# A change to a kernel

A Trainium2 kernel in raw Bass. Each change is traced through the code before it is run; then its result is given, and at the end why.

## The inputs

From the reference program:

~~~python
kernel_name = 'mk_flamingo_gated_d1_seqx_r4_7100e9'
~~~

The reference program's inputs, by name, type and shape:

~~~text
x: float32 [32, 112, 256]
ctx_1024: float32 [32, 375, 256]
g_xattn: float32 [1]
g_ffn: float32 [1]
L0_xattn_wq: float32 [256, 256]
L0_xattn_bq: float32 [256]
L0_xattn_wk: float32 [256, 256]
L0_xattn_bk: float32 [256]
L0_xattn_wv: float32 [256, 256]
L0_xattn_bv: float32 [256]
L0_xattn_wo: float32 [256, 256]
L0_xattn_bo: float32 [256]
L0_ffn_router_w: float32 [256, 8]
L0_ffn_w1: float32 [256, 1024]
L0_ffn_b1: float32 [1024]
L0_ffn_w2: float32 [1024, 256]
L0_ffn_b2: float32 [256]
~~~

## The kernel

This version passes the check below. Parts that the changes do not touch are left out, as marked.

~~~python
from contextlib import ExitStack
import concourse.bass as bass
from concourse import mybir
F32 = mybir.dt.float32
F32R = mybir.dt.float32r
ALU = mybir.AluOpType
ACT = mybir.ActivationFunctionType
AX = mybir.AxisListType
NB, SQ, D = 32, 112, 256
SK = 375
SKP = SK + 1
NH, DH = 16, 16
NPAIR = NH // 2
FF, NE = 1024, 8
GB = 2
NG = NB // GB
TOK = GB * SQ
DC = D // 128
FC = FF // 128
KC, KN = 3, SK // 3
SCALE = float(DH) ** -0.5
EPS = 1e-5
LAG = 4
LAST_PAIR = NB - GB
RING = 4
VW = DH + 1
HR = 3
W_PART = 512
def stages(text):
    out = []
    for word in text.split():
        word, _, late = word.replace("-", "+-").partition("+")
        name, _, i = word.partition(".")
        out.append((name, int(i or 0), int(late or 0)))
    return out
ORDER = [stages(text) for text in (
    """st.5+1 dh.0+2 s.11+1 n2+1 dn.0+2 st.6+1 wo+1 x2n+2 st.7+1 s.12+1 st.8+1 dh.1+2 st.9+1 dn.1+2 kd.0+1
       x2t s.13+1 st.10+1 s.14+1 kd.1+1 ql+1 k.0 k.1 s.15+1 st.11+1 lo.0 rt pv.0+1 pv.1+1 xn rx rw.0 rw.1
       pv.2+1 mt cl+1 pv.3+1 rw.2 rw.3 s.0 up.0 m s.1 up.1 s.2 up.2 lo.1 s.3 au+1 up.3 s.4 up.4 lo.2 s.5
       kd.0 up.5 s.6 lo.3 lo.4 up.6 s.7 xl n1 ct s.8 up.7 s.9 v.2+1 ct-1 st.0 s.10 st.1 kd.1 s.11 rw.4 v.0
       s.12 lo.5 xt s.13 v.1 cl st.2 s.14 st.3 v.2 lo.6 rw.5 st.4 s.15 ol+1 rw.6 q.0 st.5 s.0-1 st.6 q.1""",
    """mt st.7+1 s.1 st.8+1 s.2 k.0 st.9+1 st.10+1 s.3 k.1 st.11+1 pv.0+1 pv.1+1 pv.2+1 l1-1 pv.3+1 m s.4
       au+1 rw.7+1 s.5 st.0 v.0 n2+1 s.6 st.1 s.7 v.1 st.2 st.3 s.8 s.9 n1 wo+1 st.4 s.10 qs+1 lo.7+1 xb+2""")]
SPECIAL = {k: stages(text) for k, text in (
    (-3, """"""),
    (-2, """zp zq zr ld.3 zi wk ld.2 zh cx wq l1 xn tg ld.1 wv k.0 k.1 xt ct v.0 bo ka.0 ld.0 l1-2 q.0 ld.5 q.1
       xn-2 xt-2 ld.4 ld.6 v.1 w.0 v.2"""),
    (-1, """k.0 l1-3 ct v.0 wl xn-3 lw.0 k.1 q.0-1"""),
    (0, """s.0 s.1 cl+3 q.1 s.2 zy v.1+1 s.3 s.4 s.5 on+1 s.6 v.2+1 s.7 s.8 k.0 s.9 s.10 k.1 s.11 ld.7 qs+2 v.0
       s.12 ct xl s.13 v.1 w.1 s.14 s.15 kd.1+2 ql+1 v.2 cl+2 s.0-1"""),
    (1, """mt zo s.1 s.2 kd.0+2 v.0 zv s.3 s.4 v.1 kd.1+2 ct s.5 xt-1 s.6 st.0 xb+2 on+1 st.1 s.7 cl+2 wr k.0
       st.2 s.8 qs+1 lw.1 s.9 st.3 k.1 st.4 kd.0+1 s.10 q.0-1 cl+1 st.5 s.11 m q.1-1 s.12 st.6 w.2 lw.2 pv.0
       ct-1 s.13 st.7 s.14 st.8 s.15 v.2"""),
    (2, """mt pv.1+1 on+1 s.0 s.1 pv.2+1 s.2 s.3 st.9+1 st.10+1 s.4 s.5 kd.1+2 ql+1 st.11+1 s.6 cl+1 st.0 s.7
       st.1 s.8 st.2 s.9 pv.3+1 w.3 au+1 s.10 s.11 st.3 v.0 s.12 st.4 s.13 v.1 st.5 s.14 st.6 s.15 k.0 w.4
       s.0-1"""),
    (3, """mt kd.1+2 s.1 m+1 st.7+1 k.1+1 lw.3 st.8+1 v.2+1 st.9+1 kd.0+2 s.2 s.3 n1+1 xl+1 pv.0+1 st.10+1
       st.11+1 s.4 pv.1+1 w.5 st.0 st.1 s.5 s.6 pv.2+1 pv.3+1 n2+1 ct au+1 lw.4 st.2 s.7 s.8 k.0 st.3 st.4
       cl+1 on+1 n1 k.1 st.5 w.6 s.9 s.10 st.6 pv.0 qs+1 wo+1 s.11 n2 m lw.5 v.0 wo st.7 s.12 st.8 pv.1 s.13
       st.9 x2n+1 v.1 s.14 kd.0+1 s.15 st.10 kd.1+1 lw.6 v.2 st.11 x2t-1 s.0-1 pv.2 pv.3 w.7"""),
    (4, """mt lo.0 l1 s.1 up.0 s.2 up.1 rt lo.1 lo.2 ql+1 s.3 up.2 au+1 s.4 up.3 lo.3 up.4 s.5 s.6 k.0 lo.4 k.1
       s.7 s.8 lw.7 kd.0+1 n1 up.5 up.6 ct s.9 up.7 kd.1+1 s.10 v.0 st.0 xn s.11 st.1 n2 s.12 v.1 st.2 lo.5
       s.13 rx st.3 s.14 xt xb+3 st.4 xl pv.0 m s.15 st.5 st.6 s.0-1 q.0 q.1 lo.6"""),
    (5, """mt cl+2 st.7+1 s.1 st.8+1 k.0 s.2 rw.0+1 lo.7+1 st.9+1 st.10+1 rw.1+1 l1-1 rw.2+1 rw.3+1 k.1 s.3 ct
       st.11+1 kd.0+1 kd.1+1 cl+1 pv.1+1 pv.2+1 pv.3+1 s.4 au+1 v.2+1 s.5 st.0 st.1 s.6 v.0 m s.7 st.2 s.8
       st.3 rw.4+1 wo+1 st.4 qs+1 n1 rw.5+1 rw.6+1 s.9 xb+2 v.1 rw.7+1 s.10"""),
# ... lines 67 to 76 left out
FIRST, LAST = -3, NB + LAG - 1
BATCH = {"k": 2, "v": 2, "q": GB, "wo": -2, "up": -LAG, "dh": -LAG, "dn": -LAG}
def order_of(k):
    return SPECIAL.get(k, ORDER[k % GB])
# ... lines 81 to 95 left out
BANKS = bank_plan()
class At:
    def __init__(self, it, k):
        self.it, self.k = it, k
        self.j = k % GB
        self.ring = k % RING
        self.par = k % 2
        self.gpar = (k // GB) % 2
        self.gquad = (k // GB) % 4
        self.order = order_of(k)
        self.exists = not isinstance(it, int) or 0 <= k < NB
    def shift(self, d):
        return At(self.it, self.k + d)
    def count(self, per, off=0):
        return self.it * (8 * per) + self.k * per + off
    def group(self, per=1, off=0):
        return self.it * (8 // GB * per) + (self.k // GB) * per + off
def past(value):
    return not isinstance(value, int) or value > 0
def held(engine, passed, *waits):
    for s, v in waits:
        if past(v):
            engine.wait_ge(s, v)
            engine.sem_inc(passed, 1)
def build(nc, x, ctxT, g_xattn, g_ffn, wq, bq, wk, bk, wv, bv, wo, bo, wr, w1, b1, w2, b2, out):
    with ExitStack() as ctx:
        def sb(name, shape, dt=F32):
            return ctx.enter_context(nc.sbuf_tensor(name, shape, dt))
        def ps(name):
            return ctx.enter_context(nc.psum_tensor(name, [128, 512], F32))
        def sem(name):
            return ctx.enter_context(nc.semaphore(name))
        WQ = [sb("WQ_HI", [128, DC, D], F32R), sb("WQ_LO", [128, DC, D], F32R)]
        WK = [sb("WK_HI", [128, DC, D], F32R), sb("WK_LO", [128, DC, D], F32R)]
        WV = [sb("WV_HI", [128, DC, D], F32R), sb("WV_LO", [128, DC, D], F32R)]
        WO = sb("WO", [128, DC, D])
        WR = sb("WR", [128, DC, NE])
# ... lines 133 to 135 left out
        BQ = sb("BQ", [128, DC])
        BK = sb("BK", [128, DC])
        B1 = sb("B1", [128, FC])
        BV = sb("BV", [KN, D])
        BO = sb("BO", [SQ, D])
        B2 = sb("B2", [SQ, D])
        GATE = sb("GATE", [128, 2])
        TG = sb("TG", [128, 2])
        IDENT = sb("IDENT", [128, 128])
        MHALF = sb("MHALF", [SQ, GB])
        X = sb("X", [SQ, 4, GB, D])
        CTRAW = sb("CTRAW", [128, DC, SK])
        CT = [sb("CT_HI", [128, 2, DC, SKP], F32R), sb("CT_LO", [128, 2, DC, SKP], F32R)]
# ... lines 149 to 152 left out
        XN = sb("XN", [SQ, GB, D])
        XT = [sb("XT_HI", [128, DC, TOK], F32R), sb("XT_LO", [128, DC, TOK], F32R)]
        QHI = sb("QHI", [128, DC, TOK], F32R)
        QLO = sb("QLO", [128, DC, TOK], F32R)
        QS = sb("QS", [128, 2, 2, NPAIR, TOK], F32R)
        KHI = sb("KHI", [128, DC, SKP], F32R)
        KLO = sb("KLO", [128, DC, SKP], F32R)
        KS = sb("KS", [128, RING, NPAIR, SKP], F32R)
        VA = sb("VA", [KN, RING, KC, NH, VW])
        NEGM = sb("NEGM", [SQ, 2, NH])
        MHI = sb("MHI", [NH, SQ], F32R)
        MLO = sb("MLO", [NH, SQ], F32R)
        PROBS = sb("PROBS", [128, KC * NH * SQ])
        AU = sb("AU", [128, 4 * SQ])
        RINV = sb("RINV", [SQ, 4, 4])
        AN = sb("AN", [SQ, 4, 4, DH])
        ANT = sb("ANT", [128, DC, SQ])
# ... lines 170 to 174 left out
        HG = sb("HG", [128, HR, TOK])
        HT = [sb("HT_HI", [128, FC, TOK], F32R), sb("HT_LO", [128, FC, TOK], F32R)]
        LG = sb("LG", [SQ, GB, NE])
        SORTED = sb("SORTED", [SQ, GB, NE])
        DIFF = sb("DIFF", [SQ, GB, NE])
        ER = sb("ER", [SQ, GB, NE])
        ZR = sb("ZR", [SQ, 4, GB])
        PR = sb("PR", [SQ, GB, 2])
        WN = sb("WN", [SQ, GB, 2])
        WS = sb("WS", [SQ, GB])
        WT = sb("WT", [SQ, GB])
        QD = nc.dram_tensor("q_parts", (2, 2, 64, DC * TOK), F32, kind="Internal").ap()
        S_BANK = [ps("S0"), ps("S1")]
        T_BANK = [ps("T0"), ps("T1")]
        P_BANK = [ps("P0"), ps("P1")]
        OT = ps("OT")
        TR = ps("TR")
        sp_passed = sem("sp_passed")
# ... lines 193 to 196 left out
        wq_loaded = sem("wq_loaded")
        w_loaded = sem("w_loaded")
# ... lines 199 to 202 left out
        w_split = sem("w_split")
        bias_loaded = sem("bias_loaded")
        proj_loaded = sem("proj_loaded")
        rest_loaded = sem("rest_loaded")
        x_loaded = [sem("x_loaded0"), sem("x_loaded1")]
        ct_loaded = sem("ct_loaded")
        ct_hi_done = sem("ct_hi_done")
        ct_lo_done = sem("ct_lo_done")
        pads_zeroed = sem("pads_zeroed")
        qs_low_zeroed = sem("qs_low_zeroed")
        qs_high_zeroed = sem("qs_high_zeroed")
# ... lines 214 to 217 left out
        ones_done = sem("ones_done")
        tanh_done = sem("tanh_done")
        bo_done = sem("bo_done")
        ident_done = sem("ident_done")
# ... lines 222 to 231 left out
        qhi_done = sem("qhi_done")
        qlo_done = sem("qlo_done")
        qs_loaded = sem("qs_loaded")
# ... lines 235 to 239 left out
        qhi_stored = sem("qhi_stored")
        qlo_stored = sem("qlo_stored")
        v_ready = sem("v_ready")
        v_done = sem("v_done")
# ... lines 244 to 251 left out
        pv_done = sem("pv_done")
# ... lines 253 to 257 left out
        ant_done = sem("ant_done")
        wo_ready = sem("wo_ready")
# ... lines 260 to 289 left out
        QS_LOADS = 3 * 2
        N_PROJ = 1 + 2
        N_REST = 1 + 2 + 1 + 4
        TURNED = TR[:, 0:DC * TOK].rearrange("p (c n) -> p c n", c=DC)
        B2W = XN[:, 0, :]
        PT = PROBS[:, :].rearrange("p (k n) -> p k n", k=KC)
        def raw(first, chunks, width):
            return PROBS[:, first:first + chunks * width].rearrange("p (c n) -> p c n", c=chunks)
        THIRD = NH * SQ
        WK_IN, WV_IN, WQ_IN = raw(0, DC, D), raw(THIRD, DC, D), raw(2 * THIRD, DC, D)
        W_IN = HG[:, :, :].rearrange("p r n -> p (r n)")[:, 0:W_PART]
        def w_part(i):
            if i < 4:
                c, n = i % 2, slice(W_PART * (i // 2), W_PART * (i // 2 + 1))
                return w1[c * 128:(c + 1) * 128, n], W_IN, W1[0][:, c, n], W1[1][:, c, n]
            c = slice(2 * (i - 4), 2 * (i - 3))
            return (w2[c.start * 128:c.stop * 128].rearrange("(c p) n -> p c n", p=128),
                    W_IN.rearrange("p (c n) -> p c n", c=2), W2[0][:, c, :], W2[1][:, c, :])
        def head(h):
            return 2 * NPAIR // DC * (h // 2 % DC) + 2 * (h // 2 // DC) + h % 2
        def move_k(engine, b, high):
            for p in (0, 2, 1, 3):
                slots = KS[32 if high else 0:96 if high else 32, b.ring, DC * p:DC * (p + 1), :]
                part = (KHI if high else KLO)[32 * p:32 * p + 32, :, :].rearrange("p c n -> p (c n)").bitcast(F32)
                if high:
                    part = part.unsqueeze(1).to_broadcast([32, 2, DC * SKP])
                engine.dma_start(slots.rearrange("p c n -> p (c n)").bitcast(F32),
                                 part).then_inc(khi_moved if high else klo_moved, 16)
        SPLIT = {"wk": (WK_IN, WK, wk_loaded, wk_split), "wq": (WQ_IN, WQ, wq_loaded, wq_split),
                 "wv": (WV_IN, WV, wv_loaded, wv_split)}
        LOW_ON_DVE = ("wk", "wq")
        block = ctx.enter_context(nc.Block())
        def run(engine, step):
            for k in range(FIRST, LAST + 1):
                step(At(0, k))
        @block.sync
        def _(sp):
            def load(dst, src, loaded):
                sp.dma_start(dst, src).then_inc(loaded, 16)
            def at(first, n):
                return slice(first, first + n) if isinstance(first, int) else bass.ds(sp.snap(first), n)
            def stack_q(g):
                for hh in range(2):
                    for first, step, part in ((DH * hh, 1, 0), (32 + 2 * DH * hh, 2, 0), (33 + 2 * DH * hh, 2, 1)):
                        sp.dma_start(QS[first:first + step * DH:step, g.gpar, hh, :, :].rearrange(
                                         "r (p c) n -> r p (c n)", c=DC).bitcast(F32),
                                     QD[part, hh].rearrange("(p r) n -> r p n", p=4)).then_inc(qs_loaded, 16)
            def step(now):
                for op, i, late in now.order:
# ... lines 339 to 341 left out
                    if op == "ld":
                        if i == 0:
                            load(X[:, 0, :, :], x[0:GB].rearrange("j q d -> q j d"), x_loaded[0])
                        if i == 1:
                            load(WQ_IN, wq.rearrange("(c p) n -> p c n", p=128), wq_loaded)
# ... lines 347 to 355 left out
                        if i == 6:
                            load(BV[:, :], bv.partition_broadcast(KN), proj_loaded)
# ... lines 358 to 361 left out
                    if op == "lw":
                        src, raw_in, _, _ = w_part(i)
                        if i:
                            sp.wait_ge(w_split, 2 * i)
                        load(raw_in, src, w_loaded)
                    if op == "wl":
# ... lines 368 to 371 left out
                        for i in range(2):
                            for c in range(DC):
                                load(WO[64 * i + 32 * c:64 * i + 32 * c + 32, :, :],
                                     wo[128 * c + 32 * i:128 * c + 32 * i + 96].rearrange("(k r) n -> r k n", r=32)[:, 0:3:2, :],
                                     rest_loaded)
# ... lines 377 to 382 left out
                    if op == "ql" and nxt.exists:
# ... lines 384 to 390 left out
                        stack_q(nxt)
# ... lines 392 to 399 left out
                    if op == "qs" and ng.exists:
                        held(sp, sp_passed, (qs_loaded, ng.group(QS_LOADS * 16)), (qhi_done, ng.group(DC, DC)))
                        for hh in range(2):
                            sp.dma_start(QD[0, hh], QHI[64 * hh:64 * hh + 64, :, :].rearrange(
                                "p c n -> p (c n)").bitcast(F32)).then_inc(qhi_stored, 16)
                        held(sp, sp_passed, (qlo_done, ng.group(DC, DC)))
                        for hh in range(2):
                            sp.dma_start(QD[1, hh], QLO[64 * hh:64 * hh + 64, :, :].rearrange(
                                "p c n -> p (c n)").bitcast(F32)).then_inc(qlo_stored, 16)
# ... lines 409 to 419 left out
        def _(pool):
            latest = [(ident_done, 2)]
            def rstd(mv, ve, res, ve_sem, res_sem, n):
                pool.tensor_scalar(ve[:, :], mv[:, :, 1], EPS, None, ALU.add).then_inc(ve_sem, 1)
                pool.wait_ge(ve_sem, n)
                pool.tensor_tensor(res[:, :], ve[:, :], MHALF[:, :], ALU.pow).then_inc(res_sem, 1)
                latest[0] = (res_sem, n)
            def step(now):
                for op, i, late in now.order:
# ... lines 429 to 452 left out
                    if op == "w":
# ... lines 454 to 457 left out
                    if op == "bo":
                        pool.wait_ge(tanh_done, 1)
                        pool.wait_ge(rest_loaded, 16 * N_REST)
# ... lines 461 to 463 left out
                    if op == "ct" and b.shift(3).exists:
# ... lines 465 to 467 left out
                        pool.tensor_copy(CT[0][:, n3.par, :, 0:SK], CTRAW[:, :, :]).then_inc(ct_hi_done, 1)
# ... lines 469 to 472 left out
                    if op == "on":
                        slot = b.k + 1
                        pool.wait_ge(*latest[0])
                        pool.memset(KS[96:98, slot, :, :].bitcast(F32), 1.0).then_inc(ones_done, 1)
                        pool.wait_ge(ones_done, slot + 1)
# ... lines 478 to 511 left out
        def _(act):
            def step(now):
                for stage in now.order:
# ... lines 515 to 527 left out
                    if op == "ka":
                        act.wait_ge(khi_done if i == 0 else klo_done, nn.count(2, 2))
                        move_k(act, nn, i == 0)
                    if op == "cx":
                        act.wait_ge(ct_loaded, 16)
                        act.activation(CT[0][:, 0, :, 0:SK], CTRAW[:, :, :], ACT.Copy).then_inc(ct_hi_done, 1)
                    if op == "tg":
# ... lines 535 to 572 left out
                    if op == "au" and prv.exists:
                        act.wait_ge(pv_done, prv.count(4, 4))
                        if past(prv.count(1)):
                            act.wait_ge(ot_turned, prv.count(1))
                        act.activation(AU[:, :], OT[:, 0:4 * SQ], ACT.Copy).then_inc(au_done, 1)
                    if op == "n2" and pp2.exists:
                        act.wait_ge(an_turned, pp2.count(1, 1))
                        if past(pp2.count(1)):
                            act.wait_ge(wo_ready, pp2.count(1))
                        act.activation(ANT[:, :, :], TR[:, 0:DC * SQ].rearrange("p (c q) -> p c q", c=DC),
                                       ACT.Copy).then_inc(ant_done, 1)
# ... lines 584 to 603 left out
        def _(dve):
            def step(now):
                for stage in now.order:
# ... lines 607 to 616 left out
                    if op == "zo":
# ... lines 618 to 629 left out
                    if op == "wr":
# ... lines 631 to 666 left out
                    if op == "v" and nn.exists:
                        dve.wait_ge(v_ready, nn.count(3, i + 1))
                        if i == 0 and past(nn.count(4, -12)):
                            dve.wait_ge(pv_done, nn.count(4, -12))
                        dve.tensor_tensor(VA[:, nn.ring, i, :, 0:DH],
                                          bank[0:KN, 0:D].rearrange("p (h d) -> p h d", h=NH),
                                          BV[:, :].rearrange("p (h d) -> p h d", h=NH), ALU.add).then_inc(v_done, 1)
# ... lines 674 to 782 left out
        def _(pe):
            last = {0: [], 1: [], "TR": []}
            def take(bank, read_sem, value):
                for s, n in last[bank]:
                    pe.wait_ge(s, n)
                last[bank] = [(read_sem, value)]
            def exact(out, lhs, rhs, chunks=range(DC), first=0, last=DC - 1):
                for c in chunks:
                    for n, (a, w) in enumerate(((0, 0), (0, 1), (1, 0))):
                        mm = pe.matmul(out, lhs(a, c), rhs(w, c), start=(c == first and n == 0),
                                       stop=(c == last and n == 2))
                return mm
            def step(now):
                for stage in now.order:
# ... lines 797 to 801 left out
                    if op == "mt" and prv.exists:
# ... lines 803 to 819 left out
                    if op == "st" and prv.exists:
                        pp, k = i // KC, i % KC
                        if i == 0:
                            if prv.k < RING:
                                pe.wait_ge(ones_done, prv.k + 1)
# ... lines 825 to 834 left out
                    if op == "pv" and prv.exists:
# ... lines 836 to 843 left out
                        for k in range(KC):
                            for j in range(4):
                                h = 4 * i + j
                                mm = pe.matmul(OT[32 * j:32 * j + VW, i * SQ:(i + 1) * SQ],
                                               VA[:, prv.ring, k, head(h), :], PT[0:KN, k, h * SQ:(h + 1) * SQ],
                                               start=(k == 0), stop=(k == KC - 1))
                        mm.then_inc(pv_done, 1)
                    if op == "n1" and pp2.exists:
                        take("TR", an_done, pp2.count(1, 1))
                        pe.wait_ge(au_done, pp2.count(1, 1))
                        for s in range(4):
                            mm = pe.transpose(TR[0:SQ, s * 128:(s + 1) * 128], AU[:, s * SQ:(s + 1) * SQ],
                                              IDENT[:, :])
                        mm.then_inc(ot_turned, 1)
                    if op == "n2" and pp2.exists:
                        take("TR", ant_done, pp2.count(1, 1))
# ... lines 860 to 865 left out
                    if op == "wo" and pp2.exists:
                        take(p, x1_done, pp2.count(1, 1))
                        pe.wait_ge(ant_done, pp2.count(1, 1))
                        if pp2.k == 0:
                            pe.wait_ge(rest_loaded, 16 * N_REST)
                        for c in range(DC):
                            mm = pe.matmul(P_BANK[p][0:SQ, 0:D], ANT[:, c, :], WO[:, c, :],
                                           start=(c == 0), stop=(c == DC - 1))
                        mm.then_inc(wo_ready, 1)
# ... lines 875 to 954 left out
def kernel(**inputs):
# ... lines 956 to 958 left out
    def columns(v):
        return np.ascontiguousarray(np.reshape(v, (-1, 128)).T)
    def heads_apart(w):
        return np.ascontiguousarray(w.reshape(-1, DC, 4, 2, DH).transpose(0, 1, 3, 2, 4).reshape(w.shape))
# ... lines 963 to 984 left out
    aps = {n: nc.dram_tensor(f"in_{n}", v.shape, mybir.dt.from_np(v.dtype), kind="ExternalInput").ap()
           for n, v in laid.items()}
    out = nc.dram_tensor("out_y", (NB, SQ, D), F32, kind="ExternalOutput").ap()
# ... lines 988 to 991 left out
~~~

## The check

Each version is built for the chip and then run in the instruction-level simulator with its race detector on. The run must end, and the outputs must be finite and agree with the reference within bounds. A version can fail by a data race, a semaphore race, a deadlock, NaN or inf, wrong values, a read of memory that it has not written, or a refusal by the build. The simulator fills memory that was never written with NaN and refuses most reads of bytes that still belong to an earlier tile.

## Change 1, to the kernel above

~~~diff
--- before.py
+++ after.py
@@ -23,8 +23,11 @@
 LAG = 4
 LAST_PAIR = NB - GB
 RING = 4
+VRING = 3
 VW = DH + 1
+AUP = 3 * 32 + VW
 HR = 3
+HOT = 6
 W_PART = 512
 def stages(text):
     out = []
@@ -36,34 +39,34 @@
 ORDER = [stages(text) for text in (
     """st.5+1 dh.0+2 s.11+1 n2+1 dn.0+2 st.6+1 wo+1 x2n+2 st.7+1 s.12+1 st.8+1 dh.1+2 st.9+1 dn.1+2 kd.0+1
        x2t s.13+1 st.10+1 s.14+1 kd.1+1 ql+1 k.0 k.1 s.15+1 st.11+1 lo.0 rt pv.0+1 pv.1+1 xn rx rw.0 rw.1
-       pv.2+1 mt cl+1 pv.3+1 rw.2 rw.3 s.0 up.0 m s.1 up.1 s.2 up.2 lo.1 s.3 au+1 up.3 s.4 up.4 lo.2 s.5
-       kd.0 up.5 s.6 lo.3 lo.4 up.6 s.7 xl n1 ct s.8 up.7 s.9 v.2+1 ct-1 st.0 s.10 st.1 kd.1 s.11 rw.4 v.0
-       s.12 lo.5 xt s.13 v.1 cl st.2 s.14 st.3 v.2 lo.6 rw.5 st.4 s.15 ol+1 rw.6 q.0 st.5 s.0-1 st.6 q.1""",
+       pv.2+1 mt cl+1 pv.3+1 rw.2 rw.3 s.0 v.0+1 up.0 m s.1 v.1+1 up.1 s.2 up.2 lo.1 s.3 au+1 up.3 s.4 up.4 lo.2 s.5
+       kd.0 up.5 s.6 lo.3 lo.4 up.6 s.7 xl n1 s.8 up.7 s.9 v.2+1 ct st.0 s.10 st.1 kd.1 s.11 rw.4
+       s.12 lo.5 xt s.13 st.2 s.14 st.3 lo.6 rw.5 st.4 s.15 ol+1 rw.6 q.0 st.5 s.0-1 st.6 q.1""",
     """mt st.7+1 s.1 st.8+1 s.2 k.0 st.9+1 st.10+1 s.3 k.1 st.11+1 pv.0+1 pv.1+1 pv.2+1 l1-1 pv.3+1 m s.4
-       au+1 rw.7+1 s.5 st.0 v.0 n2+1 s.6 st.1 s.7 v.1 st.2 st.3 s.8 s.9 n1 wo+1 st.4 s.10 qs+1 lo.7+1 xb+2""")]
+       au+1 rw.7+1 s.5 st.0 v.0+1 n2+1 s.6 st.1 s.7 v.1+1 v.2+1 ct cl+1 st.2 st.3 s.8 s.9 n1 wo+1 st.4 s.10 qs+1 lo.7+1 xb+2""")]
 SPECIAL = {k: stages(text) for k, text in (
     (-3, """"""),
-    (-2, """zp zq zr ld.3 zi wk ld.2 zh cx wq l1 xn tg ld.1 wv k.0 k.1 xt ct v.0 bo ka.0 ld.0 l1-2 q.0 ld.5 q.1
-       xn-2 xt-2 ld.4 ld.6 v.1 w.0 v.2"""),
-    (-1, """k.0 l1-3 ct v.0 wl xn-3 lw.0 k.1 q.0-1"""),
-    (0, """s.0 s.1 cl+3 q.1 s.2 zy v.1+1 s.3 s.4 s.5 on+1 s.6 v.2+1 s.7 s.8 k.0 s.9 s.10 k.1 s.11 ld.7 qs+2 v.0
-       s.12 ct xl s.13 v.1 w.1 s.14 s.15 kd.1+2 ql+1 v.2 cl+2 s.0-1"""),
-    (1, """mt zo s.1 s.2 kd.0+2 v.0 zv s.3 s.4 v.1 kd.1+2 ct s.5 xt-1 s.6 st.0 xb+2 on+1 st.1 s.7 cl+2 wr k.0
-       st.2 s.8 qs+1 lw.1 s.9 st.3 k.1 st.4 kd.0+1 s.10 q.0-1 cl+1 st.5 s.11 m q.1-1 s.12 st.6 w.2 lw.2 pv.0
-       ct-1 s.13 st.7 s.14 st.8 s.15 v.2"""),
-    (2, """mt pv.1+1 on+1 s.0 s.1 pv.2+1 s.2 s.3 st.9+1 st.10+1 s.4 s.5 kd.1+2 ql+1 st.11+1 s.6 cl+1 st.0 s.7
-       st.1 s.8 st.2 s.9 pv.3+1 w.3 au+1 s.10 s.11 st.3 v.0 s.12 st.4 s.13 v.1 st.5 s.14 st.6 s.15 k.0 w.4
+    (-2, """la.0 la.1 zi zp zq ld.3 ld.2 ld.5 ld.4 hot.0 hot.1 hot.2 hot.3 on wk zh l1 zr cx cl+1 ld.7 wq hot.4 xn k.0
+       k.1 xt wv v.0 ka.0 q.0 q.1 qa qs kd.1 hot.5 cy ct v.1 v.2 ql-1 qb l1-2 xn-2 xt-2 cl xl-2 ld.6 tg"""),
+    (-1, """k.0 l1-3 v.0 xn-3 k.1 kd.0 kd.1 ct v.1 wl lw.0 v.2 q.0-1"""),
+    (0, """s.0 s.1 q.1 s.2 zy s.3 s.4 s.5 s.6 s.7 s.8 k.0 s.9 s.10 k.1 s.11 cl+1 qs v.0
+       s.12 ct lw.1 s.13 v.1 s.14 s.15 v.2 s.0-1"""),
+    (1, """mt zo s.1 s.2  zv ww bv bw bs bo w.0 s.3 s.4  ct s.5 xt-1 s.6 st.0 xb+2 st.1 s.7 wr k.0
+       st.2 s.8 s.9 st.3 k.1 st.4 kd.0+1 kd.1+1 s.10 q.0-1 cl+1 st.5 s.11 m q.1-1 s.12 st.6 pv.0
+       s.13 st.7 s.14 st.8 s.15 """),
+    (2, """mt kd.0+1 kd.1+1 m pv.1+1 s.0 s.1 pv.2+1 s.2 s.3 st.9+1 st.10+1 s.4 s.5 ql+1 st.11+1 s.6 cl+1 st.0 s.7
+       st.1 s.8 st.2 s.9 pv.3+1 v.0+1 v.1+1 v.2+1 au+1 s.10 s.11 st.3  s.12 st.4 s.13  st.5 s.14 st.6 s.15 k.0 lw.2 w.1 ct lw.3 w.2 lw.4 w.3
        s.0-1"""),
-    (3, """mt kd.1+2 s.1 m+1 st.7+1 k.1+1 lw.3 st.8+1 v.2+1 st.9+1 kd.0+2 s.2 s.3 n1+1 xl+1 pv.0+1 st.10+1
-       st.11+1 s.4 pv.1+1 w.5 st.0 st.1 s.5 s.6 pv.2+1 pv.3+1 n2+1 ct au+1 lw.4 st.2 s.7 s.8 k.0 st.3 st.4
-       cl+1 on+1 n1 k.1 st.5 w.6 s.9 s.10 st.6 pv.0 qs+1 wo+1 s.11 n2 m lw.5 v.0 wo st.7 s.12 st.8 pv.1 s.13
-       st.9 x2n+1 v.1 s.14 kd.0+1 s.15 st.10 kd.1+1 lw.6 v.2 st.11 x2t-1 s.0-1 pv.2 pv.3 w.7"""),
-    (4, """mt lo.0 l1 s.1 up.0 s.2 up.1 rt lo.1 lo.2 ql+1 s.3 up.2 au+1 s.4 up.3 lo.3 up.4 s.5 s.6 k.0 lo.4 k.1
-       s.7 s.8 lw.7 kd.0+1 n1 up.5 up.6 ct s.9 up.7 kd.1+1 s.10 v.0 st.0 xn s.11 st.1 n2 s.12 v.1 st.2 lo.5
-       s.13 rx st.3 s.14 xt xb+3 st.4 xl pv.0 m s.15 st.5 st.6 s.0-1 q.0 q.1 lo.6"""),
-    (5, """mt cl+2 st.7+1 s.1 st.8+1 k.0 s.2 rw.0+1 lo.7+1 st.9+1 st.10+1 rw.1+1 l1-1 rw.2+1 rw.3+1 k.1 s.3 ct
-       st.11+1 kd.0+1 kd.1+1 cl+1 pv.1+1 pv.2+1 pv.3+1 s.4 au+1 v.2+1 s.5 st.0 st.1 s.6 v.0 m s.7 st.2 s.8
-       st.3 rw.4+1 wo+1 st.4 qs+1 n1 rw.5+1 rw.6+1 s.9 xb+2 v.1 rw.7+1 s.10"""),
+    (3, """mt m s.1 st.7+1 k.1+1 st.8+1  st.9+1 s.2 s.3 n1+1 xl+1 pv.0+1 st.10+1
+       st.11+1 s.4 pv.1+1 lw.5 w.4 st.0 st.1 s.5 s.6 pv.2+1 pv.3+1 v.0+1 v.1+1 v.2+1 n2+1 ct au+1 lw.6 w.5 st.2 s.7 s.8 k.0 st.3 st.4
+       cl+1 n1 k.1 st.5 lw.7 w.6 s.9 s.10 st.6 pv.0 qs+1 wo+1 s.11 n2 wo st.7 s.12 st.8 pv.1 s.13
+       st.9 x2n+1  s.14 kd.0+1 s.15 st.10 kd.1+1 lw.8 w.7 st.11 x2t-1 s.0-1 pv.2 pv.3"""),
+    (4, """mt m v.0+1 v.1+1 v.2+1 lo.0 l1 s.1 up.0 s.2 up.1 rt lo.1 lo.2 ql+1 s.3 up.2 au+1 s.4 up.3 lo.3 up.4 s.5 s.6 k.0 lo.4 k.1
+       s.7 s.8 kd.0+1 n1 up.5 up.6 ct s.9 up.7 kd.1+1 s.10  st.0 xn s.11 st.1 n2 s.12  st.2 lo.5
+       s.13 rx st.3 s.14 xt xb+3 st.4 xl pv.0 s.15 st.5 st.6 s.0-1 q.0 q.1 lo.6"""),
+    (5, """mt m cl+2 st.7+1 s.1 st.8+1 k.0 s.2 rw.0+1 lo.7+1 st.9+1 st.10+1 rw.1+1 l1-1 rw.2+1 rw.3+1 k.1 s.3 ct
+       st.11+1 kd.0+1 kd.1+1 cl+1 pv.1+1 pv.2+1 pv.3+1 v.0+1 v.1+1 v.2+1 s.4 au+1  s.5 st.0 st.1 s.6  s.7 st.2 s.8
+       st.3 rw.4+1 wo+1 st.4 qs+1 n1 rw.5+1 rw.6+1 s.9 xb+2  rw.7+1 s.10"""),
     (32, """st.5+1 s.11+1 n2+1 pv.0+1 st.6+1 s.12+1 st.7+1 s.13+1 wo+1 s.14+1 st.8+1 st.9+1 s.15+1 x2n+2 dh.0+2
        mt pv.1+1 pv.2+1 x2t st.10+1 st.11+1 dn.0+2 rt st.0 st.1 rx dh.1+2 st.2 rw.0 rw.1 rw.2 rw.3 st.3 au+1
        rw.4 pv.3+1 st.4 st.5 dn.1+2 st.6 rw.5 st.7 pv.0 rw.6 rw.7 lo.0 st.8 st.9 pv.1 st.10 st.11 n1 up.0
@@ -128,7 +131,7 @@
         WQ = [sb("WQ_HI", [128, DC, D], F32R), sb("WQ_LO", [128, DC, D], F32R)]
         WK = [sb("WK_HI", [128, DC, D], F32R), sb("WK_LO", [128, DC, D], F32R)]
         WV = [sb("WV_HI", [128, DC, D], F32R), sb("WV_LO", [128, DC, D], F32R)]
-        WO = sb("WO", [128, DC, D])
+        WO = [sb("WO_HI", [128, DC, D], F32R), sb("WO_LO", [128, DC, D], F32R)]
         WR = sb("WR", [128, DC, NE])
         WR2 = sb("WR2", [128, DC, 2, NE], F32R)
         W1 = [sb("W1_HI", [128, DC, FF], F32R), sb("W1_LO", [128, DC, FF], F32R)]
@@ -136,7 +139,6 @@
         BQ = sb("BQ", [128, DC])
         BK = sb("BK", [128, DC])
         B1 = sb("B1", [128, FC])
-        BV = sb("BV", [KN, D])
         BO = sb("BO", [SQ, D])
         B2 = sb("B2", [SQ, D])
         GATE = sb("GATE", [128, 2])
@@ -158,7 +160,7 @@
         KHI = sb("KHI", [128, DC, SKP], F32R)
         KLO = sb("KLO", [128, DC, SKP], F32R)
         KS = sb("KS", [128, RING, NPAIR, SKP], F32R)
-        VA = sb("VA", [KN, RING, KC, NH, VW])
+        VA = sb("VA", [KN, VRING, KC, NH, VW])
         NEGM = sb("NEGM", [SQ, 2, NH])
         MHI = sb("MHI", [NH, SQ], F32R)
         MLO = sb("MLO", [NH, SQ], F32R)
@@ -166,7 +168,7 @@
         AU = sb("AU", [128, 4 * SQ])
         RINV = sb("RINV", [SQ, 4, 4])
         AN = sb("AN", [SQ, 4, 4, DH])
-        ANT = sb("ANT", [128, DC, SQ])
+        ANT = [sb("ANT_HI", [128, DC, SQ], F32R), sb("ANT_LO", [128, DC, SQ], F32R)]
         X1 = sb("X1", [SQ, 2, GB, D])
         BST2 = sb("BST2", [SQ, GB, 6])
         MV2 = sb("MV2", [SQ, 2, GB, 2])
@@ -216,6 +218,7 @@
         va_ones_done = sem("va_ones_done")
         mhalf_done = sem("mhalf_done")
         ones_done = sem("ones_done")
+        ones_moved = sem("ones_moved")
         tanh_done = sem("tanh_done")
         bo_done = sem("bo_done")
         ident_done = sem("ident_done")
@@ -255,7 +258,15 @@
         rinv_done = sem("rinv_done")
         an_done = sem("an_done")
         an_turned = sem("an_turned")
-        ant_done = sem("ant_done")
+        anthi_done = sem("anthi_done")
+        antlo_done = sem("antlo_done")
+        bv_turned = sem("bv_turned")
+        bvhi_done = sem("bvhi_done")
+        bvlo_done = sem("bvlo_done")
+        bvwo_ready = sem("bvwo_ready")
+        wo_split = sem("wo_split")
+        wo_loaded = sem("wo_loaded")
+        bosum_done = sem("bosum_done")
         wo_ready = sem("wo_ready")
         x1_done = sem("x1_done")
         stats2_done = sem("stats2_done")
@@ -288,8 +299,9 @@
         y_done = sem("y_done")
         out_stored = sem("out_stored")
         QS_LOADS = 3 * 2
-        N_PROJ = 1 + 2
-        N_REST = 1 + 2 + 1 + 4
+        BV = AN[0:1, :, :, :].rearrange("o s j d -> o (s j d)")
+        N_PROJ = 2
+        N_REST = 1 + 2 + 1 + 2
         TURNED = TR[:, 0:DC * TOK].rearrange("p (c n) -> p c n", c=DC)
         B2W = XN[:, 0, :]
         PT = PROBS[:, :].rearrange("p (k n) -> p k n", k=KC)
@@ -298,6 +310,7 @@
         THIRD = NH * SQ
         WK_IN, WV_IN, WQ_IN = raw(0, DC, D), raw(THIRD, DC, D), raw(2 * THIRD, DC, D)
         W_IN = HG[:, :, :].rearrange("p r n -> p (r n)")[:, 0:W_PART]
+        WO_IN = W_IN.rearrange("p (c n) -> p c n", c=DC)
         def w_part(i):
             if i < 4:
                 c, n = i % 2, slice(W_PART * (i // 2), W_PART * (i // 2 + 1))
@@ -315,6 +328,16 @@
                     part = part.unsqueeze(1).to_broadcast([32, 2, DC * SKP])
                 engine.dma_start(slots.rearrange("p c n -> p (c n)").bitcast(F32),
                                  part).then_inc(khi_moved if high else klo_moved, 16)
+        def stack_q(engine, g, halves):
+            for hh in halves:
+                for first, step, part in ((DH * hh, 1, 0), (32 + 2 * DH * hh, 2, 0), (33 + 2 * DH * hh, 2, 1)):
+                    engine.dma_start(QS[first:first + step * DH:step, g.gpar, hh, :, :].rearrange(
+                                         "r (p c) n -> r p (c n)", c=DC).bitcast(F32),
+                                     QD[part, hh].rearrange("(p r) n -> r p n", p=4)).then_inc(qs_loaded, 16)
+        def store_q(engine, src, part, stored):
+            for hh in range(2):
+                engine.dma_start(QD[part, hh], src[64 * hh:64 * hh + 64, :, :].rearrange(
+                    "p c n -> p (c n)").bitcast(F32)).then_inc(stored, 16)
         SPLIT = {"wk": (WK_IN, WK, wk_loaded, wk_split), "wq": (WQ_IN, WQ, wq_loaded, wq_split),
                  "wv": (WV_IN, WV, wv_loaded, wv_split)}
         LOW_ON_DVE = ("wk", "wq")
@@ -328,22 +351,12 @@
                 sp.dma_start(dst, src).then_inc(loaded, 16)
             def at(first, n):
                 return slice(first, first + n) if isinstance(first, int) else bass.ds(sp.snap(first), n)
-            def stack_q(g):
-                for hh in range(2):
-                    for first, step, part in ((DH * hh, 1, 0), (32 + 2 * DH * hh, 2, 0), (33 + 2 * DH * hh, 2, 1)):
-                        sp.dma_start(QS[first:first + step * DH:step, g.gpar, hh, :, :].rearrange(
-                                         "r (p c) n -> r p (c n)", c=DC).bitcast(F32),
-                                     QD[part, hh].rearrange("(p r) n -> r p n", p=4)).then_inc(qs_loaded, 16)
             def step(now):
                 for op, i, late in now.order:
                     b = now.shift(-late)
                     nxt, nn, n4 = b.shift(1), b.shift(2), b.shift(4)
                     prv, ng, pg = b.shift(-1), b.shift(GB), b.shift(-LAG)
                     if op == "ld":
-                        if i == 0:
-                            load(X[:, 0, :, :], x[0:GB].rearrange("j q d -> q j d"), x_loaded[0])
-                        if i == 1:
-                            load(WQ_IN, wq.rearrange("(c p) n -> p c n", p=128), wq_loaded)
                         if i == 2:
                             load(CTRAW[:, :, :], ctxT[0].rearrange("p (c n) -> p c n", c=DC), ct_loaded)
                         if i == 3:
@@ -354,26 +367,34 @@
                         if i == 5:
                             load(WV_IN, wv.rearrange("(c p) n -> p c n", p=128), wv_loaded)
                         if i == 6:
-                            load(BV[:, :], bv.partition_broadcast(KN), proj_loaded)
                             for col, src in enumerate((g_xattn, g_ffn)):
                                 load(GATE[:, col:col + 1], src.partition_broadcast(128), proj_loaded)
                         if i == 7:
                             load(X[:, 1, :, :], x[GB:2 * GB].rearrange("j q d -> q j d"), x_loaded[1])
+                    if op == "on":
+                        sp.wait_ge(ones_done, 1)
+                        sp.dma_start(KS[96:98, :, :, :].rearrange("p r s n -> p (r s) n").bitcast(F32),
+                                     AU[0:2, 0:SKP].unsqueeze(1).to_broadcast([2, RING * NPAIR, SKP])).then_inc(ones_moved, 16)
                     if op == "lw":
-                        src, raw_in, _, _ = w_part(i)
-                        if i:
-                            sp.wait_ge(w_split, 2 * i)
-                        load(raw_in, src, w_loaded)
+                        if i == 0:
+                            for j in range(2):
+                                for c in range(DC):
+                                    load(WO_IN[64 * j + 32 * c:64 * j + 32 * c + 32, :, :],
+                                         wo[128 * c + 32 * j:128 * c + 32 * j + 96].rearrange("(k r) n -> r k n", r=32)[:, 0:3:2, :],
+                                         wo_loaded)
+                        else:
+                            src, raw_in, _, _ = w_part(i - 1)
+                            sp.wait_ge(*((wo_split, 2) if i == 1 else (w_split, 2 * i - 2)))
+                            load(raw_in, src, w_loaded)
                     if op == "wl":
                         load(B1[:, :], b1, rest_loaded)
                         load(BO[:, :], bo.partition_broadcast(SQ), rest_loaded)
                         load(B2[:, :], b2.partition_broadcast(SQ), rest_loaded)
                         load(WR[:, :, :], wr.rearrange("(c p) n -> p c n", p=128), rest_loaded)
-                        for i in range(2):
-                            for c in range(DC):
-                                load(WO[64 * i + 32 * c:64 * i + 32 * c + 32, :, :],
-                                     wo[128 * c + 32 * i:128 * c + 32 * i + 96].rearrange("(k r) n -> r k n", r=32)[:, 0:3:2, :],
-                                     rest_loaded)
+                        for c in range(DC):
+                            load(BV[:, 128 * c:128 * (c + 1)].rearrange("o (i t r) -> o i t r", i=2, t=2),
+                                 bv[64 * c:64 * c + 192].rearrange("(t i r) -> i t r", i=2, r=32)[:, 0:3:2, :].unsqueeze(0),
+                                 rest_loaded)
                     if op == "m" and prv.exists:
                         cols = slice(prv.j * SQ, (prv.j + 1) * SQ)
                         held(sp, sp_passed, (mhi_done, prv.count(1, 1)))
@@ -388,7 +409,7 @@
                             sp.wait_ge(qs_high_zeroed, 1)
                         if nxt.k == GB:
                             sp.wait_ge(qs_next_zeroed, 1)
-                        stack_q(nxt)
+                        stack_q(sp, nxt, range(1 if nxt.k == 0 else 2))
                     if op == "kd" and nn.exists:
                         held(sp, sp_passed, (st_ready, nn.count(12, -36)),
                              (khi_done if i == 0 else klo_done, nn.count(2, 2)))
@@ -398,14 +419,11 @@
                         held(sp, sp_passed, (ct_lo_done, n4.count(1)))
                         sp.dma_start(CTRAW[:, :, :], src).then_inc(ct_loaded, 16)
                     if op == "qs" and ng.exists:
-                        held(sp, sp_passed, (qs_loaded, ng.group(QS_LOADS * 16)), (qhi_done, ng.group(DC, DC)))
-                        for hh in range(2):
-                            sp.dma_start(QD[0, hh], QHI[64 * hh:64 * hh + 64, :, :].rearrange(
-                                "p c n -> p (c n)").bitcast(F32)).then_inc(qhi_stored, 16)
+                        if ng.k:
+                            held(sp, sp_passed, (qs_loaded, ng.group(QS_LOADS * 16)), (qhi_done, ng.group(DC, DC)))
+                            store_q(sp, QHI, 0, qhi_stored)
                         held(sp, sp_passed, (qlo_done, ng.group(DC, DC)))
-                        for hh in range(2):
-                            sp.dma_start(QD[1, hh], QLO[64 * hh:64 * hh + 64, :, :].rearrange(
-                                "p c n -> p (c n)").bitcast(F32)).then_inc(qlo_stored, 16)
+                        store_q(sp, QLO, 1, qlo_stored)
                     if op == "xl" and b.exists and b.shift(2 * GB).exists:
                         src = x[at(b.group(GB, 2 * GB), GB)].rearrange("j q d -> q j d")
                         held(sp, sp_passed, (x1_done, b.group(GB, -GB)), (xn_done, b.group(GB, GB)))
@@ -450,6 +468,11 @@
                         pool.tensor_tensor(parts[1][:, :, :], raw_in, parts[0][:, :, :].bitcast(F32),
                                            ALU.subtract).then_inc(split, 1)
                         latest[0] = (split, 2)
+                    if op == "ww":
+                        pool.wait_ge(wo_split, 1)
+                        pool.tensor_tensor(WO[1][:, :, :], WO_IN, WO[0][:, :, :].bitcast(F32),
+                                           ALU.subtract).then_inc(wo_split, 1)
+                        latest[0] = (wo_split, 2)
                     if op == "w":
                         _, raw_in, high, low = w_part(i)
                         pool.wait_ge(w_split, 2 * i + 1)
@@ -457,7 +480,7 @@
                         latest[0] = (w_split, 2 * i + 2)
                     if op == "bo":
                         pool.wait_ge(tanh_done, 1)
-                        pool.wait_ge(rest_loaded, 16 * N_REST)
+                        pool.wait_ge(bosum_done, 1)
                         pool.tensor_scalar(BO[:, :], BO[:, :], TG[0:SQ, 0:1], None, ALU.mult).then_inc(bo_done, 1)
                         pool.wait_ge(bo_done, 1)
                         latest[0] = (bo_done, 1)
@@ -465,16 +488,12 @@
                         n3 = b.shift(3)
                         last = n3.shift(-2)
                         held(pool, pool_passed, (k_ready, last.count(2, 2)), (v_ready, last.count(3, 3)), (ct_loaded, n3.count(16, 16)))
-                        pool.tensor_copy(CT[0][:, n3.par, :, 0:SK], CTRAW[:, :, :]).then_inc(ct_hi_done, 1)
+                        if n3.k > 1:
+                            pool.tensor_copy(CT[0][:, n3.par, :, 0:SK], CTRAW[:, :, :]).then_inc(ct_hi_done, 1)
                         pool.wait_ge(ct_hi_done, n3.count(1, 1))
                         pool.tensor_tensor(CT[1][:, n3.par, :, 0:SK], CTRAW[:, :, :],
                                            CT[0][:, n3.par, :, 0:SK].bitcast(F32), ALU.subtract).then_inc(ct_lo_done, 1)
                         latest[0] = (ct_lo_done, n3.count(1, 1))
-                    if op == "on":
-                        slot = b.k + 1
-                        pool.wait_ge(*latest[0])
-                        pool.memset(KS[96:98, slot, :, :].bitcast(F32), 1.0).then_inc(ones_done, 1)
-                        pool.wait_ge(ones_done, slot + 1)
                     if op == "lo" and pg.exists and not (pg.k == LAST_PAIR and i % 2):
                         n = pg.group(FC, i // 2 + 1 if pg.k == LAST_PAIR else i + 1)
                         if i == 0 and past(pg.group(GB)):
@@ -525,12 +544,35 @@
                         _, raw_in, high, _ = w_part(i)
                         act.wait_ge(w_loaded, 16 * (i + 1))
                         act.activation(high, raw_in, ACT.Copy).then_inc(w_split, 1)
+                    if op == "qa":
+                        act.wait_ge(qhi_done, DC)
+                        store_q(act, QHI, 0, qhi_stored)
+                    if op == "qb":
+                        act.wait_ge(qhi_stored, 32)
+                        act.wait_ge(qlo_stored, 32)
+                        act.wait_ge(qs_low_zeroed, 1)
+                        act.wait_ge(qs_high_zeroed, 1)
+                        stack_q(act, At(0, 0), range(1, 2))
+                    if op == "la" and i == 0:
+                        act.dma_start(X[:, 0, :, :], x[0:GB].rearrange("j q d -> q j d")).then_inc(x_loaded[0], 16)
+                    if op == "la" and i == 1:
+                        act.dma_start(WQ_IN, wq.rearrange("(c p) n -> p c n", p=128)).then_inc(wq_loaded, 16)
                     if op == "ka":
                         act.wait_ge(khi_done if i == 0 else klo_done, nn.count(2, 2))
                         move_k(act, nn, i == 0)
+                    if op == "ww":
+                        act.wait_ge(wo_loaded, 16 * 2 * DC)
+                        act.activation(WO[0][:, :, :], WO_IN, ACT.Copy).then_inc(wo_split, 1)
+                    if op == "bv":
+                        act.wait_ge(bv_turned, 1)
+                        act.activation(ANT[0][:, :, :], TR[:, 0:DC * SQ].rearrange("p (c q) -> p c q", c=DC),
+                                       ACT.Copy).then_inc(bvhi_done, 1)
                     if op == "cx":
                         act.wait_ge(ct_loaded, 16)
                         act.activation(CT[0][:, 0, :, 0:SK], CTRAW[:, :, :], ACT.Copy).then_inc(ct_hi_done, 1)
+                    if op == "cy":
+                        act.wait_ge(ct_loaded, 32)
+                        act.activation(CT[0][:, 1, :, 0:SK], CTRAW[:, :, :], ACT.Copy).then_inc(ct_hi_done, 1)
                     if op == "tg":
                         act.wait_ge(proj_loaded, 16 * N_PROJ)
                         act.activation(TG[:, :], GATE[:, :], ACT.Tanh).then_inc(tanh_done, 1)
@@ -572,15 +614,19 @@
                                        ACT.Exp, scale=SCALE).then_inc(exp_done, 1)
                     if op == "au" and prv.exists:
                         act.wait_ge(pv_done, prv.count(4, 4))
+                        if prv.k == 0:
+                            act.wait_ge(ones_moved, 16)
                         if past(prv.count(1)):
                             act.wait_ge(ot_turned, prv.count(1))
                         act.activation(AU[:, :], OT[:, 0:4 * SQ], ACT.Copy).then_inc(au_done, 1)
                     if op == "n2" and pp2.exists:
                         act.wait_ge(an_turned, pp2.count(1, 1))
+                        if pp2.k == 0:
+                            act.wait_ge(bvwo_ready, 1)
                         if past(pp2.count(1)):
                             act.wait_ge(wo_ready, pp2.count(1))
-                        act.activation(ANT[:, :, :], TR[:, 0:DC * SQ].rearrange("p (c q) -> p c q", c=DC),
-                                       ACT.Copy).then_inc(ant_done, 1)
+                        act.activation(ANT[0][:, :, :], TR[:, 0:DC * SQ].rearrange("p (c q) -> p c q", c=DC),
+                                       ACT.Copy).then_inc(anthi_done, 1)
                     if op == "x2t" and pg.exists:
                         act.wait_ge(x2t_ready, pg.group(1, 1))
                         act.activation(XT[0][:, :, :], TURNED, ACT.Copy).then_inc(x2thi_done, 1)
@@ -614,6 +660,8 @@
                             dve.memset(part[:, :, :, SK:SKP].bitcast(F32), 0.0).then_inc(pads_zeroed, 1)
                     if op == "zq":
                         dve.memset(QS[:, 0, 1, :, :].bitcast(F32), 0.0).then_inc(qs_high_zeroed, 1)
+                    if op == "on":
+                        dve.memset(AU[0:2, 0:SKP], 1.0).then_inc(ones_done, 1)
                     if op == "zo":
                         dve.memset(OT[:, :], 0.0).then_inc(ot_zeroed, 1)
                     if op in SPLIT and op in LOW_ON_DVE:
@@ -627,6 +675,20 @@
                                           CT[0][:, 0, :, 0:SK].bitcast(F32), ALU.subtract).then_inc(ct_lo_done, 1)
                     if op == "tg":
                         dve.wait_ge(tanh_done, 1)
+                    if op == "bv":
+                        dve.wait_ge(bvhi_done, 1)
+                        dve.tensor_tensor(ANT[1][:, :, :], TR[:, 0:DC * SQ].rearrange("p (c q) -> p c q", c=DC),
+                                          ANT[0][:, :, :].bitcast(F32), ALU.subtract).then_inc(bvlo_done, 1)
+                    if op == "bs":
+                        dve.wait_ge(bvwo_ready, 1)
+                        dve.wait_ge(rest_loaded, 16 * N_REST)
+                        dve.tensor_tensor(BO[:, :], TR[0:SQ, 0:D], BO[:, :], ALU.add).then_inc(bosum_done, 1)
+                    if op == "n2" and pp2.exists:
+                        dve.wait_ge(anthi_done, pp2.count(1, 1))
+                        if past(pp2.count(1)):
+                            dve.wait_ge(wo_ready, pp2.count(1))
+                        dve.tensor_tensor(ANT[1][:, :, :], TR[:, 0:DC * SQ].rearrange("p (c q) -> p c q", c=DC),
+                                          ANT[0][:, :, :].bitcast(F32), ALU.subtract).then_inc(antlo_done, 1)
                     if op == "wr":
                         dve.wait_ge(rest_loaded, 16 * N_REST)
                         dve.tensor_copy(WR2[:, :, 0, :], WR[:, :, :]).then_inc(wr_split, 1)
@@ -666,11 +728,10 @@
                                                  op0=ALU.add, op1=ALU.subtract).then_inc(qlo_done, 1)
                     if op == "v" and nn.exists:
                         dve.wait_ge(v_ready, nn.count(3, i + 1))
-                        if i == 0 and past(nn.count(4, -12)):
-                            dve.wait_ge(pv_done, nn.count(4, -12))
-                        dve.tensor_tensor(VA[:, nn.ring, i, :, 0:DH],
-                                          bank[0:KN, 0:D].rearrange("p (h d) -> p h d", h=NH),
-                                          BV[:, :].rearrange("p (h d) -> p h d", h=NH), ALU.add).then_inc(v_done, 1)
+                        if i == 0 and past(nn.count(4, -8)):
+                            dve.wait_ge(pv_done, nn.count(4, -8))
+                        dve.tensor_copy(VA[:, nn.k % VRING, i, :, 0:DH],
+                                        bank[0:KN, 0:D].rearrange("p (h d) -> p h d", h=NH)).then_inc(v_done, 1)
                     if op == "n1" and pp2.exists:
                         turned = TR[0:SQ, 0:512].rearrange("p (s j e) -> p s j e", s=4, j=4)
                         dve.wait_ge(ot_turned, pp2.count(1, 1))
@@ -799,6 +860,11 @@
                     nn, prv, pp2 = b.shift(2), b.shift(-1), b.shift(-2)
                     ng, pg = b.shift(GB), b.shift(-LAG)
                     p = BANKS.get((now.k, stage), 0)
+                    if op == "hot":
+                        if i == 0:
+                            pe.wait_ge(ident_done, 2)
+                        for n in range(HOT):
+                            pe.transpose(T_BANK[1][:, 0:128], IDENT[:, :], IDENT[:, :])
                     if op == "mt" and prv.exists:
                         take("TR", mlo_done, prv.count(1, 1))
                         pe.wait_ge(max_done, prv.count(16, 16))
@@ -820,8 +886,8 @@
                     if op == "st" and prv.exists:
                         pp, k = i // KC, i % KC
                         if i == 0:
-                            if prv.k < RING:
-                                pe.wait_ge(ones_done, prv.k + 1)
+                            if prv.k == 0:
+                                pe.wait_ge(ones_moved, 16)
                             pe.wait_ge(m_loaded, prv.count(32, 32))
                         if past(prv.count(12, i - 1)):
                             pe.wait_ge(exp_done, prv.count(12, i - 1))
@@ -845,33 +911,43 @@
                             for j in range(4):
                                 h = 4 * i + j
                                 mm = pe.matmul(OT[32 * j:32 * j + VW, i * SQ:(i + 1) * SQ],
-                                               VA[:, prv.ring, k, head(h), :], PT[0:KN, k, h * SQ:(h + 1) * SQ],
+                                               VA[:, prv.k % VRING, k, head(h), :], PT[0:KN, k, h * SQ:(h + 1) * SQ],
                                                start=(k == 0), stop=(k == KC - 1))
                         mm.then_inc(pv_done, 1)
                     if op == "n1" and pp2.exists:
                         take("TR", an_done, pp2.count(1, 1))
                         pe.wait_ge(au_done, pp2.count(1, 1))
                         for s in range(4):
-                            mm = pe.transpose(TR[0:SQ, s * 128:(s + 1) * 128], AU[:, s * SQ:(s + 1) * SQ],
-                                              IDENT[:, :])
+                            mm = pe.transpose(TR[0:SQ, s * 128:s * 128 + AUP], AU[0:AUP, s * SQ:(s + 1) * SQ],
+                                              IDENT[0:AUP, 0:AUP])
                         mm.then_inc(ot_turned, 1)
                     if op == "n2" and pp2.exists:
-                        take("TR", ant_done, pp2.count(1, 1))
+                        take("TR", antlo_done, pp2.count(1, 1))
                         pe.wait_ge(an_done, pp2.count(1, 1))
                         for c in range(DC):
                             mm = pe.transpose(TR[:, c * SQ:(c + 1) * SQ],
                                               AN[:, 2 * c:2 * c + 2, :, :].rearrange("p s j d -> p (s j d)"),
                                               IDENT[0:SQ, 0:SQ])
                         mm.then_inc(an_turned, 1)
+                    if op == "bv":
+                        take("TR", bvlo_done, 1)
+                        pe.wait_ge(rest_loaded, 16 * N_REST)
+                        pe.wait_ge(ones_done, 1)
+                        for c in range(DC):
+                            mm = pe.matmul(TR[:, c * SQ:(c + 1) * SQ], BV[:, 128 * c:128 * (c + 1)], AU[0:1, 0:SQ],
+                                           start=True, stop=True)
+                        mm.then_inc(bv_turned, 1)
+                    if op == "bw":
+                        take("TR", bosum_done, 1)
+                        pe.wait_ge(wo_split, 2)
+                        pe.wait_ge(bvlo_done, 1)
+                        exact(TR[0:SQ, 0:D], lambda part, c: ANT[part][:, c, :],
+                              lambda part, c: WO[part][:, c, :]).then_inc(bvwo_ready, 1)
                     if op == "wo" and pp2.exists:
                         take(p, x1_done, pp2.count(1, 1))
-                        pe.wait_ge(ant_done, pp2.count(1, 1))
-                        if pp2.k == 0:
-                            pe.wait_ge(rest_loaded, 16 * N_REST)
-                        for c in range(DC):
-                            mm = pe.matmul(P_BANK[p][0:SQ, 0:D], ANT[:, c, :], WO[:, c, :],
-                                           start=(c == 0), stop=(c == DC - 1))
-                        mm.then_inc(wo_ready, 1)
+                        pe.wait_ge(antlo_done, pp2.count(1, 1))
+                        exact(P_BANK[p][0:SQ, 0:D], lambda part, c: ANT[part][:, c, :],
+                              lambda part, c: WO[part][:, c, :]).then_inc(wo_ready, 1)
                     if op == "k" and nn.exists:
                         take(p, klo_done, nn.count(2, i + 1))
                         if nn.k == 0:
~~~

### Trace

1. The hunks in order.
 - Constants VRING=3, AUP=96+17=113 and HOT=6 are added.
 - The stage orders are rewritten.
 - `WO` and `ANT` become HI/LO pairs; `VA` shrinks to 3 slots; `BV` becomes a view of `AN[0:1]`.
 - Semaphores are added for the ones row, ANT, bias and WO split; `N_PROJ=2`, `N_REST=6`.
 - `WO_IN` is a view of HG. `stack_q`/`store_q` are shared by SP and ACT.
 - SP gets `on` and a shifted `lw`; Pool gets `ww`, a changed `bo` and a changed `ct`; ACT gets `la qa qb ww bv cy`; DVE gets `on bv bs n2` and a biasless `v`; PE gets `hot bv bw`, a smaller `n1` and a split `wo`.

2. Load counts. `wl` issues B1, BO, B2, WR and two BV pieces: 6 = 1+2+1+2. `ld.6` issues two GATE loads, so `N_PROJ=2`. `lw.0` issues 4 loads, giving wo_loaded 64 = `16 * 2 * DC`. All three totals agree.

3. V ring. `v` for nn waits `nn.count(4, -8)` = 4(nn-2), which means pv of batches 0..nn-3 is done, and batch nn-3 is the previous tenant of slot nn%3. Steps -2, -1 and 0 fill batches 0, 1, 2. In step 2, `v.0+1` has nn=3 and waits 4; `pv.3+1` (prv=0) precedes it. Step 3: nn=4 waits 8, after `pv.3+1` for prv=1. Step 4: nn=5 waits 12, met by `pv.3` of step 3. Step 6: nn=7 waits 20, after `pv.3+1` for prv=4. Step 30 has nn=31, the last. Each batch appears once, and writer and reader both index k % VRING.

4. CT ring. `cl` loads: step -2 batches 1 and 2, step 0 batch 3, then 4, 5, 6; step 5 loads 7 and 8; later steps load k+3. `ct` handles n3=k+3 at every step from -2. It waits v_ready for batch k+1, which step k's `+1` stages produce. Does the halved copy lose a high part? Batch 0 gets `cx`, batch 1 gets `cy` (ct_loaded 32), and n3>1 stays on Pool. The Pool wait `ct_hi_done` ≥ 2 at n3=1 needs both ACT copies. Complete.

5. Stages waiting on text-later ones. At step 1, Pool `ct` (n3=4) needs `cl+1`, which SP issues after `kd.0+1 kd.1+1`. Those need khi_done/klo_done 6, from step 0, and `cl+1` needs ct_lo_done 4, from step 0's `ct`. PE waits at `st.0` for m_loaded 32, issued by SP after the same items, none of which needs PE past `st.0`. In step 0, SP `lw.1` waits wo_split 2, from `ww` in step 1. Before `ww` stand only `mt zo s.1 s.2 zv`, which need no later SP work, since K of batch 1 moved in step -1. No cycle among the printed waits.

6. Weight parts. `lw.i` loads part i-1 and waits w_split 2(i-1): `lw.2` waits 2, `lw.8` waits 14. `w.(i-1)` waits w_loaded 16i. Steps 2 and 3 alternate lw and w in that order, and the wait on w_split keeps HG from being reloaded before both halves read it. `lw.1` follows both reads of WO_IN by `wo_split, 2`.

7. Query path. Group 0: ACT `qa` stores high (32), SP `qs` stores low (32). SP stacks hh=0, ACT `qb` stacks hh=1 after both stores and both zeroings. The six loads give qs_loaded 96. The Trainium skill's DMA page says a partial count tells nothing; the group-1 stores wait for the full 96. SP's own store waits for group 0 are partly left out (lines 384-389).

8. Ones row. DVE writes `AU[0:2, 0:SKP]`, SP copies it to `KS[96:98]` as [2, 32, 376]; PE waits ones_moved at prv.k==0. move_k touches partitions 0-95 only. Can ACT overwrite AU early? `au` at prv.k==0 waits ones_moved and pv_done 4, and PE's `bv` read comes before; ACT itself also waited bv_turned. Guarded.

9. Bias arithmetic. Normalised rows sum to 1, so the V bias contributes bv@WO. WO partition 64j+32c+r, chunk k, holds row 128c+32j+64k+r. BV position 64i+32t+r in chunk c holds 64c+128t+32i+r; with i=j, t=c the two match. `head(h)` for h=8k+l gives the same row. bv's slice ends at 64+192=256, in bounds. BO becomes BO+bv@WO in `bs`, then is scaled by tanh in `bo`, which is the original form.

10. Bias ordering. PE `bv` waits rest_loaded and ones_done, and takes TR behind mlo_done. ACT makes ANT_HI, DVE makes ANT_LO, and `bw` takes TR after bvlo_done and waits wo_split 2. DVE `bs` waits bvwo_ready, and the next TR user waits bosum_done. `n2` of batch 0 waits bvwo_ready on ACT, and DVE follows anthi_done. AN's first overwrite by `n1` waits ot_turned, after PE's BV reads. Two `start=True` matmuls share TR, but the PSUM page says only bits clear, not data, and neither piece accumulates.

11. Removed waits. PE's rest_loaded wait at `wo` moves to `bv`, and ACT inherits it through bv_turned. Pool inherits it through bosum_done. `bo` precedes the first `xb+2` in step 1.

12. Steady n2. `take("TR", antlo_done)` covers both readers, because DVE writes after anthi_done. Overwriting ANT waits wo_ready of the previous batch on both engines. The DVE subtract has one PSUM input, which is legal.

13. `n1` writes columns s*128..s*128+112. The last needed one is j=3, the sum, 96+16=112, so it is covered. The input `AU[0:113]` with IDENT 113×113 fits in shape. AU rows between heads come from OT zeroed by `zo`.

14. `hot` transposes into T1 behind ident_done 2, before any printed `st`; PE writes complete in order. SBUF falls: +2048 (WO), +896 (ANT), -1024 (BV), -3264 (VA) bytes.

15. K moves: batch 0 in step -2, 1 in -1, 2 in 1, 3 in 2, 4 in 3. Slot 0 reuse by nn=4 waits st_ready 12. `xl-2` waits xn_done 2, so x_loaded[0] cannot mix its first two loads.

16. Nothing found fails. The riskiest access is the reuse of AU and AN for the ones and bias rows; `act.wait_ge(ones_moved, 16)` and PE order before ot_turned close it. The remaining risk lies in left-out waits around the reordered start-up. A pass is forecast.

Verdict before the run: it passes the check (chance of passing: 77 in 100).

### Result

The version deadlocked.

~~~text
DeadlockException: Deadlock detected!
simulate(): machine quiescent with 7 timeline(s) still parked — deadlock:
  Core 0: ACT waits for PE, PE waits for SP, SP waits for ACT.
  Core 0: ACT is stuck at I-2804 (EventSemaphore, just before kernel.py:583): mt_ready (Sem156) is 3 and must be >= 4. PE I-8711 (Matmult, kernel.py:871) would add 1, but comes 27 instructions after I-8681, where PE is stuck; 28 more instructions would add to it.
  Core 0: PE is stuck at I-8681 (EventSemaphore, just before kernel.py:884): qs_loaded (Sem144) is 192 and must be >= 288. SP I-244 (DMACopy, kernel.py:334) would add 16, but comes 7 instructions after I-233, where SP is stuck; 83 more instructions would add to it.
  Core 0: SP is stuck at I-233 (EventSemaphore, just before kernel.py:401): mhi_done (Sem157) is 3 and must be >= 4. ACT I-2805 (Activation, kernel.py:583) would add 1, but comes 1 instruction after I-2804, where ACT is stuck; 28 more instructions would add to it.
  Core 0: PL is stuck at I-1429 (TensorCopy, kernel.py:502): gelu_done (Sem188) is 0 and must be >= 1. ACT I-2809 (Activation, kernel.py:643) would add 1, but comes 4 instructions after I-2804, where ACT is stuck; 127 more instructions would add to it.
  Core 0: DVE is stuck at I-5157 (EventSemaphore, just before kernel.py:709): s_ready (Sem154) is 64 and must be >= 65. PE I-8682 (Matmult, kernel.py:884) would add 1, but comes 1 instruction after I-8681, where PE is stuck; 447 more instructions would add to it.
~~~

## Trying a fix

SP is parked with `mhi_done` at 3 of 4: this is `m` for batch 3, which the change moved to the head of step 4. ACT needs `mt_ready` 4, from PE's `mt` in step 4. PE is still at `s.0-1` in step 3, the first score of batch 4, and needs group 2's queries: `qs_loaded` 96 * 3 = 288, but it is 192. Those six loads come from SP's `ql+1` in step 4, now behind `m`. The old order had `ql+1` before `m`. Pool and DVE only wait behind this ring. The repair can issue the loads before that `m`; moving `ql+1` keeps `m` early. Elsewhere `m` is safe: `s.0-1` in steps 2 and 4 stays within a group, and step 2 runs `mt` before its `s.0`.

~~~diff
--- before.py
+++ after.py
@@ -62,5 +62,5 @@
        cl+1 n1 k.1 st.5 lw.7 w.6 s.9 s.10 st.6 pv.0 qs+1 wo+1 s.11 n2 wo st.7 s.12 st.8 pv.1 s.13
        st.9 x2n+1  s.14 kd.0+1 s.15 st.10 kd.1+1 lw.8 w.7 st.11 x2t-1 s.0-1 pv.2 pv.3"""),
-    (4, """mt m v.0+1 v.1+1 v.2+1 lo.0 l1 s.1 up.0 s.2 up.1 rt lo.1 lo.2 ql+1 s.3 up.2 au+1 s.4 up.3 lo.3 up.4 s.5 s.6 k.0 lo.4 k.1
+    (4, """ql+1 mt m v.0+1 v.1+1 v.2+1 lo.0 l1 s.1 up.0 s.2 up.1 rt lo.1 lo.2 s.3 up.2 au+1 s.4 up.3 lo.3 up.4 s.5 s.6 k.0 lo.4 k.1
        s.7 s.8 kd.0+1 n1 up.5 up.6 ct s.9 up.7 kd.1+1 s.10  st.0 xn s.11 st.1 n2 s.12  st.2 lo.5
        s.13 rx st.3 s.14 xt xb+3 st.4 xl pv.0 s.15 st.5 st.6 s.0-1 q.0 q.1 lo.6"""),
~~~

SP can issue group 2's loads once the stores from step 3 have landed and group 0's readers are done; those readers stand before `s.0-1` on PE. Then 288 is reached, `mt` runs and `m` follows. No count or space changes. The left-out waits inside `ql` are likely met, since the old order also needed them before `mt` of step 4. The main risk is a second fault in later steps, above all in the rewritten `v`, `ct` and `cl` order, which recount cleanly. Chance of passing: 77 in 100.

The patched version passed the check.

The run confirms that nothing hidden behind the first deadlock fails; it was not run on a chip. The patch cures the fault: SP now issues the loads of group 2 before it waits in `m`, as it did before the change. It gives up only the head place of order 4's `m` on SP, which now also stands behind the waits of `ql+1`. The forecast guessed at those left-out waits. The printed orders show no second place to mend.

## Why change 1 failed

The rule, from the code and the message: each engine runs its own stream in order, so a wait must not need work that is queued behind another wait of the same cycle. Before the change, order 4 protected these lines by its late `m` (`... st.4 xl pv.0 m s.15`). A chip would hang as well; the Trainium skill's page on debugging hangs lists unsatisfiable semaphore waits as a cause (not run).

The trace in hindsight. Step 5 fell short. It traced orders 0 and 1 only, yet closed with "No cycle among the printed waits". Two waits of the cycle stand in left-out lines, so that sentence could not clear the order. It never walked the `m` that the change moved to the front of orders 2 to 5.

Step 7 followed group 0's query path and, of the later groups, said only that "the group-1 stores wait for the full 96". No step asked which SP stage loads group 2, or what stands before it. Step 16 then named AU and AN as the riskiest access, and its forecast of a pass was wrong.

The printed orders show the positions that matter, though PE's wait on qs_loaded and ACT's wait on mt_ready stand in left-out lines and had to be inferred before the run. The `m` hunk prints its wait on mhi_done, and `QS_LOADS = 3 * 2` gives the count for each group. The patched version changed one line of order 4 and passed, so the rest of the rewritten start-up held in the check.

Step 4 also states its source too widely. For orders -1, 0 and 1, v_ready of batch k+1 comes from un-delayed `v` stages of the preceding order, not from `+1` stages of order k. That slip causes no fault.

To carry over. When a shared stage order is rewritten, project it onto each engine's own queue. For every wait moved ahead of a load, check that its producer does not sit behind a consumer of that load, especially where a `-1` stage first uses a new group.
